# A change to a kernel

A Trainium2 kernel in raw Bass. Each change is traced through the code before it is run; then its result is given, and at the end why.

## The inputs

From the reference program:

~~~python
kernel_name = 'mk_macaron_d2_jaxref_r8_3435a4'
~~~

The reference program's inputs, by name, type and shape:

~~~text
L0_attn_x: float32 [16, 256, 128]
L0_attn_wq: float32 [128, 1024]
L0_attn_wk_down: float32 [128, 64]
L0_attn_wv_down: float32 [128, 64]
L0_attn_wk_up: float32 [32, 128]
L0_attn_wv_up: float32 [32, 128]
L0_attn_wo: float32 [1024, 128]
L0_ffn_router_w: float32 [8, 128]
L0_ffn_expert_fc: float32 [8, 128, 512]
L0_ffn_expert_proj: float32 [8, 128, 512]
L1_attn_Wq: float32 [128, 128]
L1_attn_Wk: float32 [128, 32]
L1_attn_Wv: float32 [128, 32]
L1_attn_Wo: float32 [128, 128]
L1_ffn_router_w: float32 [32, 128]
L1_ffn_router_bias: float32 [32]
L1_ffn_gate_w: float32 [32, 128, 128]
L1_ffn_up_w: float32 [32, 128, 128]
L1_ffn_down_w: float32 [32, 128, 128]
L1_ffn_sgate_w: float32 [512, 128]
L1_ffn_sup_w: float32 [512, 128]
L1_ffn_sdown_w: float32 [128, 512]
~~~

## The kernel

This version passes the check below. Parts that the changes do not touch are left out, as marked.

~~~python
import numpy as np
import concourse.bass as bass
from concourse import mybir
from contextlib import ExitStack
F32, F16, BF16, I32, U32 = (mybir.dt.float32, mybir.dt.float16, mybir.dt.bfloat16, mybir.dt.int32,
                            mybir.dt.uint32)
ALU = mybir.AluOpType
ACT = mybir.ActivationFunctionType
AX = mybir.AxisListType
P = 128
D = 128
TOKENS = 4096
NT = TOKENS // P
# ... lines 14 to 18 left out
LOGSP = 10 * float(np.log(2.0))
# ... lines 20 to 39 left out
class Signal:
    def __init__(self, sem):
        self.sem, self.base = sem, 0
    def at(self, n):
        return self.sem, n + self.base
# ... lines 45 to 58 left out
def wait(eng, signal, n):
    if not is_static(n) or n > 0:
        eng.wait_ge(*signal.at(n))
def build(nc, a, out, phases=None):
    phases = phases or PHASES
    ctx = ExitStack()
    with ctx:
        def sb(name, shape, dt):
            return ctx.enter_context(nc.sbuf_tensor(name, shape, dt))
        def signal(name):
            return Signal(ctx.enter_context(nc.semaphore(name)))
        X = sb("X", [P, NT * D], F32)
# ... lines 71 to 73 left out
        FC = [sb(f"FC{i}", [P, L0.E * 512], F16) for i in range(2)]
        PJ = [sb(f"PJ{i}", [P, L0.E * 512], F16) for i in range(2)]
# ... lines 76 to 83 left out
        IDH = sb("IDH", [P, P], F16)
# ... lines 85 to 99 left out
        BTAB = sb("BTAB", [1, 2 * P], I32)
# ... lines 101 to 107 left out
        def area(shape, dt, start=None):
            if start is not None:
                area_at[0] = start
            n = int(np.prod(shape))
            words = n if dt == F32 else -(-n // 2)
            v = AREA[:, area_at[0]:area_at[0] + words]
            area_at[0] += words
            assert area_at[0] <= AREA_WORDS
            v = v if dt == F32 else v.bitcast(dt)
            if len(shape) == 2:
                v = v.rearrange("p (a b) -> p a b", b=shape[1])
            if len(shape) == 3:
                v = v.rearrange("p (a b c) -> p a b c", b=shape[1], c=shape[2])
            return v
        LNT = area([NT * D], F32, 0)
        LG = area([L1.E * NT], F32, 0)
# ... lines 124 to 142 left out
        NM = area([2, 4], F32)
# ... lines 144 to 148 left out
        WOH = area([HEADS * D], F32)
        WLAT = [area([KV * D], F32) for _ in range(2)]
        WUPS = [area([P], F32) for _ in range(2)]
        WKV = [area([KV * D], F32) for _ in range(2)]
# ... lines 153 to 165 stand in the diff
        PF1 = area([4, 1024], F32)
        PB1 = [area([4, 1024], F16) for _ in range(2)]
        OS = area([16 * 17], F32)
# ... lines 169 to 172 left out
        WST = PF1[:, 0, 0:352 + P]
        STG = area([3, 2048], F32, 7680)
        PS = ctx.enter_context(nc.psum_tensor("PS", [P, 8, 512], F32))
        def banks(b, n=1):
            return PS[:, b:b + n, :].rearrange("p b c -> p (b c)")
# ... lines 178 to 184 left out
        w_hi, w_lo = signal("weights_hi"), signal("weights_lo")
# ... lines 186 to 194 left out
        rt_choice, rt_pos, rt_bex, rt_brow, rt_tab, rt_row = (signal(n) for n in (
            "choices", "positions", "block_experts", "block_expert_row", "block_table", "rows"))
# ... lines 197 to 219 left out
        def setup_sync(sp):
            sp.dma_start(X[:, :].rearrange("p (t d) -> p t d", d=D),
                         a["x"].rearrange("(t p) d -> p t d", p=P)).then_inc(x_loaded.sem, 16)
            sp.dma_start(BIAS[:, :], a["bias"]).then_inc(bias_loaded.sem, 16)
            for n, (src, hi, lo, m) in enumerate(splits):
                if n >= 3:
                    sp.wait_ge(*w_lo.at(n - 2))
                sp.dma_start(STG[:, n % 3, :m], src).then_inc(staged[n % 3].sem, 16)
# ... lines 228 to 236 left out
        def setup_pool(pool):
# ... lines 238 to 245 left out
            nc.gpsimd.affine_select(out=IDF[:, :], in_=IDF[:, :], compare_op=ALU.not_equal, fill=1.0, base=0,
                                    pattern=[[-1, P]], channel_multiplier=1).then_inc(cst_step.sem, 1)
            nc.gpsimd.affine_select(out=TRI[:, :], in_=ONES[:, :], compare_op=ALU.is_gt, fill=0.0, base=0,
                                    pattern=[[1, P]], channel_multiplier=-1).then_inc(consts.sem, 1)
            pool.wait_ge(*cst_step.at(3))
            nc.gpsimd.tensor_copy(IDH[:, :], IDF[:, :]).then_inc(consts.sem, 1)
        def split_scalar(act, first, last):
            for n, (src, hi, lo, m) in list(enumerate(splits))[first:last]:
                act.wait_ge(*staged[n % 3].at(16 * (n // 3 + 1)))
                nc.scalar.activation(hi, STG[:, n % 3, :m], ACT.Copy, scale=SW).then_inc(w_hi.sem, 1)
        def split_vector(dve, first, last):
            for n, (src, hi, lo, m) in list(enumerate(splits))[first:last]:
                dve.wait_ge(*w_hi.at(n + 1))
                nc.vector.scalar_tensor_tensor(out=lo, in0=STG[:, n % 3, :m], scalar=SW, in1=hi,
                                               op0=ALU.mult, op1=ALU.subtract).then_inc(w_lo.sem, 1)
        class Chain:
            def __init__(self, eng, sig, n=0):
                self.eng, self.sig, self.n = eng, sig, n
            def __call__(self, ins):
                self.n += 1
                ins.then_inc(self.sig.sem, 1)
                self.eng.wait_ge(*self.sig.at(self.n))
        def statistics(tile):
            return nc.vector.bn_stats(STAT[:, bass.ds(tile, 1), :].rearrange("p a b -> p (a b)"),
                                      X[:, bass.ds(tile * D, D)]).then_inc(ln_stat.sem, 1)
        def ln_vector(dve, first):
# ... lines 272 to 276 left out
            dve.wait_ge(*ln_stat.at(NT))
# ... lines 278 to 302 left out
            for half in range(2):
                dve.wait_ge(*ln_rstd.at(half + 1))
# ... lines 305 to 311 left out
        def ln_scalar(act):
            def hi(i):
                for u in range(2):
                    g = i * 2 + u
                    act.wait_ge(*ln_norm.at(g + 1))
                    nc.scalar.activation(XH4[:, bass.ds(g * GT, GT), 0, :],
                                         LNT[:, bass.ds(g * GC, GC)].rearrange("p (t d) -> p t d", d=D),
                                         ACT.Copy).then_inc(ln_hi.sem, 1)
            def xt(i):
                for u in range(2):
                    act.wait_ge(*ln_tr.at(i * 2 + u + 1))
                    nc.scalar.activation(XT[:, bass.ds((i * 2 + u) * 2 * GC, 2 * GC)],
                                         banks(u).bitcast(F16), ACT.Copy).then_inc(ln_xt[u].sem, 1)
# ... lines 325 to 381 left out
        def route_part(dve, L, q, link):
            E, K, ET, TQ = L.E, L.K, L.ET, L.tiles
# ... lines 384 to 443 left out
            for k in range(K):
                link(nc.vector.tensor_tensor(PICK[:, :ET], OH[k][:, :ET], SLOT[:, :ET], ALU.mult))
                link(nc.vector.reduce_sum(DST[:, k:m:K], PICK[:, :ET].rearrange("p (e t) -> p t e", t=TQ),
                                          axis=AX.X))
# ... lines 448 to 475 left out
        def route_scalar(act, L):
            if L is L1:
                ex = EX[:, :L.ET]
                for q in range(L.parts):
                    for n, v in enumerate((ex, W4[:, q * L.tiles:(q + 1) * L.tiles, :])):
                        act.wait_ge(*rt_shift.at(2 * q + n + 1))
                        nc.scalar.activation(v, v, ACT.Exp).then_inc(rt_exp.sem, 1)
# ... lines 483 to 537 left out
        def shared_add(dve, g):
            dve.wait_ge(*sh_y.at(g + 1))
            x = X[:, bass.ds(g * GC, GC)]
            nc.vector.scalar_tensor_tensor(out=x, in0=banks(4), scalar=L1.YC, in1=x,
                                           op0=ALU.mult, op1=ALU.add).then_inc(sh_add.sem, 1)
        def shared_group_vector(dve, g):
            for j in range(SC):
# ... lines 545 to 547 left out
                nc.vector.scalar_tensor_tensor(out=HF[:, j % 2, :GC], in0=banks(2 + j % 2),
                                               scalar=L1.SH / (SX * SW),
                                               in1=HA[:, (j % 2) * GC:(j % 2 + 1) * GC],
                                               op0=ALU.mult, op1=ALU.mult).then_inc(sh_h.sem, 1)
# ... lines 552 to 560 left out
        def blocks_sync(sp, L):
# ... lines 562 to 564 left out
            def of_step(parts, s):
                q = s // L.part_steps if is_static(s) else part[0]
                rows = parts[q].rearrange("(n p j) c -> p n (j c)", p=P, j=L.J)
# ... lines 568 to 589 left out
        def blocks_tensor(pe, L):
# ... lines 591 to 634 left out
            def load_experts(s, u):
                src = (BTAB[0:1, s * L.J:(s + 2) * L.J] if is_static(s) else
# ... lines 637 to 652 left out
        def blocks_scalar(act, L):
# ... lines 654 to 660 left out
            def step(s, u):
# ... lines 662 to 674 left out
                nc.scalar.activation(HH[0][:, v, :HCOL], HF[:, v, :HCOL], ACT.Copy).then_inc(bl_hi.sem, 1)
# ... lines 676 to 713 left out
        def combine_pool(pool, L):
            GK = GT * L.K
            for g in range(NG):
# ... lines 717 to 720 left out
                for c in range(GK):
                    nc.gpsimd.indirect_dma_start(
                        out=YG[:, g % 2, c * D:(c + 1) * D], out_offset=None, in_=L.ys[g * GT // L.tiles],
                        in_offset=bass.IndirectOffsetOnAxis(ap=ROW[:, g * GK + c:g * GK + c + 1], axis=0)
                    ).then_inc(cb_got[g % 2].sem, 16)
        def combine_group(dve, L, g, last):
            u, GK = g % 2, GT * L.K
            dve.wait_ge(*cb_got[u].at((g // 2 + 1) * (16 * GK)))
            if L.K == 1:
                x = X[:, g * GC:(g + 1) * GC]
                ins = nc.vector.scalar_tensor_tensor(out=x, in0=YG[:, u, :GC], scalar=L.YC, in1=x, op0=ALU.mult,
                                                     op1=ALU.add)
            else:
                dve.wait_ge(*sh_add.at(g + 1))
                for k in range(L.K):
                    for j in range(GT):
                        t, c = g * GT + j, j * L.K + k
                        x = X[:, t * D:(t + 1) * D]
                        ins = nc.vector.scalar_tensor_tensor(out=x, in0=YG[:, u, c * D:(c + 1) * D],
                                                             scalar=W4[:, t, k:k + 1], in1=x,
                                                             op0=ALU.mult, op1=ALU.add)
# ... lines 742 to 749 left out
        def combine_vector(dve, L, last):
# ... lines 751 to 755 left out
                shared_group_vector(dve, g)
                if g > NG // 2:
                    combine_group(dve, L, g - 1, last)
# ... lines 759 to 768 stand in the diff
             "scores_by_query", "max", "scores_by_key", "exp", "p_hi", "p_lo0", "values"))
        b_pack_k = signal("attn1_k_packed")
        b_plo = [b_plo, signal("attn1_p_lo1")]
        (a_w, a_cst, a_kv, a_kvc, a_prod, a_whi, a_wlo, a_z, a_zhi, a_zlo, a_s, a_mx, a_ex, a_nm, a_tr, a_phi, a_plo,
         a_o, a_ohi, a_olo, a_out, a_add, a_step) = (signal("attn0_" + n) for n in (
             "weights", "constants", "latent_products", "latent_products_read", "head_products", "head_hi",
             "head_lo", "z", "z_hi", "z_lo", "scores", "max", "exp", "normed", "transposed", "p_hi", "p_lo",
             "values", "values_hi", "values_lo", "projected", "added", "steps"))
# ... lines 777 to 784 left out
        def attn0_pool(pool):
# ... lines 786 to 788 left out
            nc.gpsimd.affine_select(out=MASK[:, :], in_=MASKF[:, :], compare_op=ALU.is_ge, fill=-1e30, base=0,
                                    pattern=[[-1, P]], channel_multiplier=1).then_inc(a_cst.sem, 1)
        def attn0_tensor(pe):
# ... lines 792 to 799 left out
            for h in range(HEADS):
                kv = h // (HEADS // KV)
                hs = slice(h * D, (h + 1) * D)
# ... lines 803 to 906 left out
        def attn0_scalar(act):
# ... lines 908 to 912 left out
            for n, w in enumerate((AH, BH)):
                nc.scalar.activation(w[0][:, :], banks(3 + 2 * n, 2), ACT.Copy, scale=SW).then_inc(a_whi.sem, 1)
# ... lines 915 to 921 left out
            def exp(g, u):
# ... lines 923 to 926 left out
                for i in range(2):
                    for q in range(2):
                        o = PF[:, s_par(u), (i * 3 + q) * P:(i * 3 + 2 * q + 1) * P]
                        ins = nc.scalar.activation(o, banks(1 + i)[:, q * P:(2 * q + 1) * P], ACT.Exp,
                                                   bias=NM[:, s_par(u), i * 2 + q:i * 2 + q + 1], scale=SCALE0,
                                                   accum_out=RS[:, s_par(u), i * 2 + q:i * 2 + q + 1])
                ins.then_inc(a_ex.sem, 1)
            def phi(g, u):
# ... lines 935 to 938 left out
                nc.scalar.activation(PTB[0][:, s_par(u), :].rearrange("p (i c) -> p i c", i=2),
                                     PS[:, 3:5, 0:3 * P], ACT.Copy, scale=SP).then_inc(a_phi.sem, 1)
# ... lines 941 to 958 left out
        def attn0_vector(dve, last):
            for n, w in enumerate((AH, BH)):
                dve.wait_ge(*a_whi.at(n + 1))
                nc.vector.scalar_tensor_tensor(out=w[1][:, :], in0=banks(3 + 2 * n, 2), scalar=SW, in1=w[0][:, :],
                                               op0=ALU.mult, op1=ALU.subtract).then_inc(a_wlo.sem, 1)
# ... lines 964 to 969 left out
            def row_max(g, u):
# ... lines 971 to 976 left out
                nc.vector.reduce_max(nm[:, :, 1], PS[:, 1:3, P:3 * P], axis=AX.X).then_inc(a_step.sem, 1)
# ... lines 978 to 990 left out
            def plo(g, u):
# ... lines 992 to 994 left out
                nc.vector.scalar_tensor_tensor(out=PTB[1][:, s_par(u), :].rearrange(two, i=2),
                                               in0=PS[:, 3:5, 0:3 * P], scalar=SP,
                                               in1=PTB[0][:, s_par(u), :].rearrange(two, i=2),
                                               op0=ALU.mult, op1=ALU.subtract).then_inc(a_plo.sem, 1)
            def olo(g, u):
                s = g * 8 + u
                dve.wait_ge(*a_ohi.at(s + 1))
                nc.vector.scalar_tensor_tensor(out=OB[1][:, s_par(u), :], in0=banks(5), scalar=1.0 / SP,
                                               in1=OB[0][:, s_par(u), :], op0=ALU.mult, op1=ALU.subtract
                                               ).then_inc(a_olo.sem, 1)
            def add(g, u):
                dve.wait_ge(*a_out.at(g * 8 + u + 1))
                x = X[:, bass.ds((g * 2 + u // 4) * 2 * D, 2 * D)]
                nc.vector.scalar_tensor_tensor(out=x, in0=banks(6 + u // 4)[:, 0:2 * D], scalar=1.0 / (SX * SW),
                                               in1=x, op0=ALU.mult, op1=ALU.add).then_inc(a_add.sem, 1)
# ... lines 1010 to 1028 left out
        ATTN0_COUNTS = {a_w: 96, a_cst: 3, a_kv: 1, a_kvc: 1, a_prod: 1, a_whi: 2, a_wlo: 2, a_add: BATCH,
                        a_step: 2 * AS}
        ATTN0_COUNTS.update({s: AS for s in (a_z, a_zhi, a_zlo, a_s, a_mx, a_ex, a_nm, a_tr, a_phi, a_plo, a_o,
                                             a_ohi, a_olo, a_out)})
# ... lines 1033 to 1039 stand in the diff
            return not is_static(i) or 0 <= c < NT
        def tile_turns(eng, turn):
            for c in range(-5, 3):
                turn(0, c)
            with eng.Fori(0, (NT - 8) // 8) as i:
                for c in range(3, 11):
                    turn(i, c)
            for c in range(NT - 5, NT + 2):
                turn(0, c)
        def attn1_sync(sp):
            for dst, name in ((WST[:, 0:352], "aqkv"), (WST[:, 352:], "awo"),
                              (COS[:, :, :], "acos"), (SIN[:, :, :], "asin")):
# ... lines 1052 to 1076 stand in the diff
                nc.gpsimd.tensor_tensor(KP[:, :, :, 8:16], k8, KP[:, :, :, 0:8], ALU.subtract
                                        ).then_inc(b_pack_k.sem, 1)
            def pack_q(i, c):
                t = i * 8 + c
                wait(pool, b_q2tr, t - 3)
                carry_wait()
                q8, qp = RF[:, c % 2, 0:P].rearrange("p (h c) -> p h c", c=8), QP[c % 4]
                nc.gpsimd.memset(qp[:, :, 24], 0.0)
                nc.gpsimd.tensor_copy(qp[:, :, 0:8], q8)
                nc.gpsimd.tensor_copy(qp[:, :, 8:16], q8).then_inc(b_pstep.sem, 1)
                wait(pool, b_pstep, 2 * t + 2)
                nc.gpsimd.tensor_tensor(qp[:, :, 16:24], q8, qp[:, :, 0:8], ALU.subtract).then_inc(b_pack.sem, 1)
            def plo(i, c, g):
                wait(pool, b_phi, 4 * (i * 8 + c) + g + 1)
                nc.gpsimd.tensor_tensor(PB1[1][:, g, :], PF1[:, g, :], PB1[0][:, g, :],
                                        ALU.subtract).then_inc(b_plo[1].sem, 1)
            def turn(i, c):
                if tile_exists(i, c + 4):
                    pack_k(i, c + 4)
                if tile_exists(i, c - 1):
                    plo(i, c - 1, 3)
                if tile_exists(i, c + 4):
                    pack_q(i, c + 4)
                if tile_exists(i, c):
                    plo(i, c, 1)
# ... lines 1102 to 1129 stand in the diff
                wait_split(pe, i, c, g)
                if g == 0:
                    wait(pe, b_oc, t)
                for r in range(4):
# ... lines 1134 to 1140 stand in the diff
            def project(i, c):
                t = i * 8 + c
# ... lines 1143 to 1154 stand in the diff
                    if tile_exists(i, c):
                        by_key(i, c, g)
                    if tile_exists(i, c + 2):
                        scores(i, c + 2, g)
                    before = c - 1 if g < 3 else c
                    if tile_exists(i, before):
                        values(i, before, (g - 3) % 4)
                    if g == 0 and tile_exists(i, c + 1):
                        wait(pe, b_m, t + 2)
                        wait(pe, b_q1, t + 3 if tile_exists(i, c + 2) else NT)
                        wait(pe, b_q2, t + 1)
                        q_four(c + 1, b_q2tr)
                    if g == 1 and tile_exists(i, c - 2):
                        wait(pe, b_olo, t - 1)
                        wait(pe, b_oadd, t - 2)
                        for n in range(2):
                            ins = nc.tensor.transpose(banks(7).bitcast(F16)[:, n * P:(n + 1) * P], ONB[n][:, :],
                                                      IDH[:, :])
                        ins.then_inc(b_otr.sem, 1)
                    if g == 1 and tile_exists(i, c + 4):
                        wait(pe, b_pack_k, t + 5)
                        if tile_exists(i, c + 1):
# ... lines 1177 to 1183 stand in the diff
                        wait(pe, b_pack, t + 4)
                        if tile_exists(i, c + 4):
                            wait(pe, b_kt, t + 5)
                        else:
                            wait(pe, b_q2, t + 2)
                        q_four(c + 3, b_q1tr)
                    if g == 3 and tile_exists(i, c - 2):
                        wait(pe, b_ot, t - 1)
                        product3(banks(7)[:, 0:D], [OTB[:, n * P:(n + 1) * P] for n in range(2)],
                                 [AO[n][:, :] for n in range(2)]).then_inc(b_y.sem, 1)
            tile_turns(pe, turn)
        def attn1_scalar(act):
# ... lines 1196 to 1202 stand in the diff
                if tile_exists(i, c - 1):
                    wait_split(act, i, c - 1, g)
                nc.scalar.activation(PF1[:, g, :], banks(4, 2), ACT.Exp, bias=LNSP[:, 0:1],
                                     scale=SCALE1).then_inc(b_exp.sem, 1)
            def phi(i, c, g):
                n = 4 * (i * 8 + c) + g
                wait(act, b_exp, n + 1)
                wait(act, b_pv, n - 3)
                nc.scalar.activation(PB1[0][:, g, :], PF1[:, g, :], ACT.Copy).then_inc(b_phi.sem, 1)
            def turn(i, c):
                t = i * 8 + c
                for g in range(4):
                    if tile_exists(i, c):
                        exp(i, c, g)
                    if g == 0 and tile_exists(i, c - 2):
                        wait(act, b_on, t - 1)
                        wait(act, b_otr, t - 2)
                        nc.scalar.activation(ONB[0][:, :], ON[:, :, :].rearrange("p h c -> p (h c)"), ACT.Copy
# ... lines 1221 to 1228 stand in the diff
                        nc.scalar.activation(OS[:, :], banks(6)[:, 0:272], ACT.Copy).then_inc(b_oc.sem, 1)
                    if g == 3 and tile_exists(i, c + 5):
                        wait(act, b_proj, t + 6)
                        v = VP[:, bass.ds(t + 5, 1), :].rearrange("p t (g c) -> p (t g) c", c=17)
                        nc.scalar.activation(v[:, :, 0:8], banks(0)[:, 320:352].rearrange("p (g c) -> p g c", c=8),
                                             ACT.Copy, scale=1.0 / SW).then_inc(b_vhi.sem, 1)
                    if g == 3 and tile_exists(i, c + 3):
                        wait(act, b_q1tr, t + 4)
                        wait(act, b_s, 4 * t + 8)
                        nc.scalar.activation(QT1[:, (c + 3) % 2, :], bank1[:, 0:512], ACT.Copy
                                             ).then_inc(b_q1.sem, 1)
                    before = c - 1 if g < 1 else c
                    if tile_exists(i, before):
                        phi(i, before, (g - 1) % 4)
            tile_turns(act, turn)
        def attn1_vector(dve, last):
            for n, (w, c, m) in enumerate(((AW, 0, 352), (AO, 352, P))):
# ... lines 1246 to 1252 stand in the diff
                wait(dve, b_pack, t - 1)
                wait(dve, b_rope, t)
                nc.vector.scalar_tensor_tensor(out=RT[:, 0, :], in0=banks(0)[:, 0:160], scalar=1.0 / SW,
                                               in1=COS[:, c % 2, :], op0=ALU.mult, op1=ALU.mult)
                nc.vector.scalar_tensor_tensor(out=RT[:, 1, :], in0=banks(0)[:, 160:320], scalar=1.0 / SW,
                                               in1=SIN[:, c % 2, :], op0=ALU.mult, op1=ALU.mult
                                               ).then_inc(b_rstep.sem, 1)
                vp = VP[:, bass.ds(t, 1), :].rearrange("p t (g c) -> p (t g) c", c=17)
                nc.vector.scalar_tensor_tensor(out=vp[:, :, 9:17],
                                               in0=banks(0)[:, 320:352].rearrange("p (g c) -> p g c", c=8),
                                               scalar=1.0 / SW, in1=vp[:, :, 0:8], op0=ALU.mult,
# ... lines 1264 to 1278 stand in the diff
                                        ALU.subtract).then_inc(b_plo[0].sem, 1)
            def norm(i, c):
                t = i * 8 + c
# ... lines 1282 to 1286 left out
                nc.vector.tensor_tensor(ON[:, :, :], ON[:, :, :], RC[:, :].unsqueeze(2).to_broadcast([P, 16, 8]),
                                        ALU.mult).then_inc(b_on.sem, 1)
            def turn(i, c):
                t = i * 8 + c
                if tile_exists(i, c + 1):
                    wait(dve, b_max, 4 * t + 8)
                    wait(dve, b_q1tr, t + 2)
                    nc.vector.tensor_scalar(QP[(c + 1) % 4][:, :, 24], MX[:, (c + 1) % 2, :], -1.0 / MSCALE, None,
                                            ALU.mult).then_inc(b_m.sem, 1)
# ... lines 1296 to 1303 stand in the diff
                    if g == 0 and tile_exists(i, c + 1):
                        wait(dve, b_q2tr, t + 2)
                        wait(dve, b_st, 4 * t)
                        nc.vector.tensor_copy(QT2[:, (c + 1) % 2, :], bank1[:, 0:512]).then_inc(b_q2.sem, 1)
                    if g == 0 and tile_exists(i, c - 2):
# ... lines 1309 to 1311 left out
                    if g == 0 and tile_exists(i, c - 1):
                        plo(i, c - 1, 2)
                    if g == 2 and tile_exists(i, c - 2):
# ... lines 1315 to 1322 stand in the diff
                    if g == 3 and tile_exists(i, c + 5):
                        rope(i, c + 5)
                    if g == 3 and tile_exists(i, c - 1):
                        wait(dve, b_olo, t - 1)
                        norm(i, c - 1)
                    if g == 3 and tile_exists(i, c - 2):
                        wait(dve, b_y, t - 1)
                        x = X[:, bass.ds((t - 2) * D, D)]
                        nc.vector.scalar_tensor_tensor(out=x, in0=banks(7)[:, 0:D], scalar=1.0 / (SX * SW), in1=x,
                                                       op0=ALU.mult, op1=ALU.add).then_inc(b_oadd.sem, 1)
            tile_turns(dve, turn)
# ... lines 1334 to 1340 stand in the diff
        ATTN1_COUNTS.update({s: 4 * NT for s in (b_s, b_max, b_st, b_exp, b_phi, b_pv)})
        ATTN1_COUNTS.update({s: 2 * NT for s in b_plo})
        def moe_counts(L):
# ... lines 1344 to 1353 left out
            if L is L1:
                c.update({rt_shift: 2 * L.parts, rt_exp: 2 * L.parts, sh_gu: NT, sh_silu: NT, sh_h: NT, sh_hi: NT, sh_lo: NT,
                          sh_y: NG, sh_add: NG, cb_step: 3 * NG})
            return c
        def counts(ph):
# ... lines 1359 to 1363 left out
            if ph == "attn1":
                c.update(ATTN1_COUNTS)
            return c
        every = [s for s in {**LN_COUNTS, **moe_counts(L0), **moe_counts(L1), **ATTN0_COUNTS,
                               **ATTN1_COUNTS}]
        def each_phase(run):
            for s in every:
                s.base = 0
            ready = [(x_loaded.sem, 16)]
            for n, ph in enumerate(phases):
# ... lines 1374 to 1376 left out
                if ph in ("moe0", "moe1"):
                    ready = [(cb_add[u].sem, cb_add[u].base) for u in range(2)]
                if ph == "attn0":
                    ready = [(a_add.sem, a_add.base)]
                if ph == "attn1":
                    ready = [(b_oadd.sem, b_oadd.base)]
# ... lines 1383 to 1385 left out
        def _(sp):
# ... lines 1387 to 1400 left out
            sp.dma_start(out.rearrange("(t p) d -> p t d", p=P),
                         X[:, :].rearrange("p (t d) -> p t d", d=D)).then_inc(written.sem, 16)
# ... lines 1403 to 1466 left out
        def _(pe):
# ... lines 1468 to 1482 left out
                    attn0_tensor(pe)
                if ph == "attn1":
                    attn1_tensor(pe)
# ... lines 1486 to 1504 stand in the diff
        "x": c(np.asarray(v["L0_attn_x"]).reshape(TOKENS, D)),
        "fc": c(np.asarray(fc).transpose(1, 0, 2).reshape(D, -1)),
        "pj": c(np.asarray(pj).reshape(8, D, 4, P).transpose(3, 0, 2, 1).reshape(P, -1)),
        "rw0": c(np.asarray(v["L0_ffn_router_w"]).T),
        "wg": c(np.asarray(v["L1_ffn_gate_w"]).transpose(2, 0, 1).reshape(D, -1)),
        "wu": c(np.asarray(v["L1_ffn_up_w"]).transpose(2, 0, 1).reshape(D, -1)),
        "wd": c(np.asarray(v["L1_ffn_down_w"]).transpose(2, 0, 1).reshape(P, -1)),
        "sg": c(np.asarray(v["L1_ffn_sgate_w"]).T),
        "su": c(np.asarray(v["L1_ffn_sup_w"]).T),
        "sd": c(np.asarray(v["L1_ffn_sdown_w"]).reshape(D, 4, P).transpose(2, 1, 0).reshape(P, -1)),
        "rw1": c(np.asarray(v["L1_ffn_router_w"]).T),
        "bias": c(np.broadcast_to(np.asarray(v["L1_ffn_router_bias"]), (P, 32))),
        "wqT": c(np.asarray(v["L0_attn_wq"]).reshape(D, HEADS, P).transpose(2, 1, 0).reshape(P, -1)),
        "woh": c(np.asarray(v["L0_attn_wo"]).reshape(HEADS, P, D).transpose(1, 0, 2).reshape(P, -1)),
        "wkdT": c(np.asarray(v["L0_attn_wk_down"]).reshape(D, KV, LAT).transpose(2, 1, 0).reshape(LAT, -1)),
        "wvdT": c(np.asarray(v["L0_attn_wv_down"]).reshape(D, KV, LAT).transpose(2, 1, 0).reshape(LAT, -1)),
        "aqkv": c(np.concatenate([aq, ak, swapped(aq), swapped(ak), av], 1)),
        "awo": c(np.asarray(v["L1_attn_Wo"])),
        "acos": cos,
        "asin": sin,
        "wku": c(np.asarray(v["L0_attn_wk_up"])),
        "wvu": c(np.asarray(v["L0_attn_wv_up"])),
    }
def kernel(**inputs):
# ... lines 1529 to 1533 left out
    aps = {n: nc.dram_tensor(f"in_{n}", laid[n].shape, F32, kind="ExternalInput").ap() for n in INS}
# ... lines 1535 to 1537 left out
    return r.results[0]["out"].reshape(16, 256, 128)
~~~

## The check

Each version is built for the chip and then run in the instruction-level simulator with its race detector on. The run must end, and the outputs must be finite and agree with the reference within bounds. A version can fail by a data race, a semaphore race, a deadlock, NaN or inf, wrong values, a read of memory that it has not written, or a refusal by the build. The simulator fills memory that was never written with NaN and refuses most reads of bytes that still belong to an earlier tile. The race detector takes semaphore waits and drains, with what follows from them, as order. Queue order serves between TensorE's matmuls and transposes, except in the row-tile case below; on another engine it does not order a compute instruction's write after an earlier compute instruction's read, whatever the distance. It also counts as data races, when nothing orders them, two engines on one PSUM bank and 32-partition quadrant, reads included; two matmuls from different row tiles of one tiling mode into one bank and quadrant; and two Pool instructions in which different Q7 cores both read or both write the same 16 partitions, the cores being counted from each operand's start partition. A wait on an engine's compute instruction covers its earlier compute instructions. Most reads of SBUF or PSUM bytes last written under another tensor's name are refused, padding included.

## Change 1, to the kernel above

~~~diff
--- before.py
+++ after.py
@@ -153,13 +153,12 @@
         AW = [area([352], F16, 0), area([352], F16)]
         AO = [area([D], F16) for _ in range(2)]
         COS, SIN = (area([2, 160], F32) for _ in range(2))
-        MASKR = area([4], F32)
         LNSP = area([1], F32)
         RT = area([2, 160], F32)
         RF = area([2, 160], F32)
         QP = [area([16, 32], F16) for _ in range(4)]
-        KP = area([4, 4, 32], F16)
-        KTB = area([2, 512], F16)
+        KP = area([4, 2, 32], F16)
+        KT = area([4, 2, 2 * P], F16)
         VP = area([NT, 68], F16)
         QT1, QT2 = (area([2, 512], F16) for _ in range(2))
         MX = area([2, 16], F32)
@@ -759,10 +758,10 @@
             shared_add(dve, NG - 1)
             combine_group(dve, L, NG - 1, last)
         bl_st = [bl_st, signal("block_stored1")]
-        (b_w, b_cst, b_whi, b_wlo, b_kb, b_pstep, b_proj, b_rope, b_vhi, b_vlo, b_pack, b_ktr, b_kt, b_q1tr, b_q1,
+        (b_w, b_cst, b_whi, b_wlo, b_pstep, b_proj, b_rope, b_vhi, b_vlo, b_pack, b_ktr, b_kt, b_q1tr, b_q1,
          b_m, b_q2tr, b_q2, b_oc, b_on, b_ohi, b_olo, b_otr, b_ot, b_y, b_oadd, b_nstep, b_rstep, b_s, b_max, b_st,
          b_exp, b_phi, b_plo, b_pv) = (signal("attn1_" + n) for n in (
-             "weights", "constants", "weights_hi", "weights_lo", "keys_masked", "pack_steps", "projected", "rotated",
+             "weights", "constants", "weights_hi", "weights_lo", "pack_steps", "projected", "rotated",
              "v_hi", "v_lo", "packed", "k_transposed", "k_copied", "q_transposed", "q_copied", "max_written",
              "q_max_transposed", "q_max_copied", "values_copied", "values_normed", "values_hi", "values_lo",
              "values_transposed", "values_t_copied", "output", "added", "norm_steps", "rotation_steps",
@@ -1033,7 +1032,11 @@
         MSCALE = 2.0 ** 14
         SCALE1 = float(D) ** -0.5 / (SX * SX)
         bank1 = banks(1).bitcast(F16)
-        KB = [w[:, :].rearrange("p (r k) -> p r k", r=4) for w in (*FC, *PJ)]
+        def rows(g, odd):
+            n = g % 2 * 2 + odd
+            return slice(32 * n, 32 * (n + 1))
+        def by_group(buf, g):
+            return buf.rearrange("p (a b c d) -> p a c d b", a=2, b=2, c=2)[:, g // 2, g % 2, :, :]
         def wait_split(eng, i, c, g):
             wait(eng, b_plo[g % 2], 2 * (i * 8 + c) + g // 2 + 1)
         def tile_exists(i, c):
@@ -1052,25 +1055,21 @@
                 sp.dma_start(dst, a[name]).then_inc(b_w.sem, 16)
         def attn1_pool(pool):
             pool.wait_ge(*ln_lo.at(NG))
-            for n, (buf, v) in enumerate([(q[:, :, :], 0.0) for q in QP] + [(KP[:, :, :, :], 0.0),
-                                                                            (MASKR[:, :], 1.0), (LNSP, LOGSP)]):
-                nc.gpsimd.memset(buf, v).then_inc(b_cst.sem, 1)
+            for q in QP:
+                nc.gpsimd.memset(q[:, :, :], 0.0).then_inc(b_cst.sem, 1)
+            nc.gpsimd.memset(KP[:, :, :, :], 0.0).then_inc(b_cst.sem, 1)
+            nc.gpsimd.memset(LNSP, LOGSP).then_inc(b_cst.sem, 1)
             ones = VP[:, :, :].rearrange("p t (g c) -> p t g c", c=17)[:, :, :, 8]
             nc.gpsimd.memset(ones, 1.0).then_inc(b_cst.sem, 1)
+            pool.wait_ge(*b_cst.at(7))
+            nc.gpsimd.memset(KP[:, :, :, 24], MSCALE).then_inc(b_cst.sem, 1)
             pool.wait_ge(*b_cst.at(8))
-            nc.gpsimd.memset(KP[:, :, :, 24], MSCALE).then_inc(b_cst.sem, 1)
-            nc.gpsimd.affine_select(out=MASKR[:, :], in_=MASKR[:, :], compare_op=ALU.is_ge, fill=0.0, base=0,
-                                    pattern=[[-32, 4]], channel_multiplier=1).then_inc(b_cst.sem, 1)
-            pool.wait_ge(*b_cst.at(10))
-            nc.gpsimd.affine_select(out=MASKR[:, :], in_=MASKR[:, :], compare_op=ALU.is_ge, fill=0.0, base=31,
-                                    pattern=[[32, 4]], channel_multiplier=-1).then_inc(b_cst.sem, 1)
-            pool.wait_ge(*b_cst.at(11))
             def pack_k(i, c):
                 t = i * 8 + c
                 wait(pool, b_rope, t + 1)
                 wait(pool, b_ktr, t)
                 carry_wait()
-                k8 = RF[:, c % 2, P:160].rearrange("p (g c) -> p g c", c=8).unsqueeze(2).to_broadcast([P, 4, 4, 8])
+                k8 = RF[:, c % 2, P:160].rearrange("p (g c) -> p g c", c=8).unsqueeze(2).to_broadcast([P, 4, 2, 8])
                 nc.gpsimd.tensor_copy(KP[:, :, :, 0:8], k8)
                 nc.gpsimd.tensor_copy(KP[:, :, :, 16:24], k8).then_inc(b_pstep.sem, 1)
                 wait(pool, b_pstep, 2 * t + 1)
@@ -1102,28 +1101,31 @@
             tile_turns(pool, turn)
         def attn1_tensor(pe):
             pe.wait_ge(*b_wlo.at(2))
-            pe.wait_ge(*b_cst.at(11))
+            pe.wait_ge(*b_cst.at(8))
             for u in range(2):
                 pe.wait_ge(*ln_xt[u].at(NG // 2))
             def scores(i, c, g):
                 t = i * 8 + c
                 wait(pe, b_q1, t + 1)
-                wait(pe, b_kb, (i * 4 + c // 2) * 2 + 2)
+                wait(pe, b_kt, (i * 4 + c // 2) * 2 + 2)
                 wait(pe, b_max, 4 * t + g)
-                for rr in range(2):
-                    ins = nc.tensor.matmul(banks(2 + rr), QT1[:, c % 2, g * P:(g + 1) * P],
-                                           KB[c // 2 % 4][:, 2 * rr:2 * rr + 2, g * 256:(g + 1) * 256],
-                                           start=True, stop=True)
+                for half in range(2):
+                    for odd in range(2):
+                        q = (g // 2 * 2 + half) * P
+                        ins = nc.tensor.matmul(banks(2 + odd)[:, half * 256:(half + 1) * 256],
+                                               QT1[rows(g, odd), c % 2, q:q + P], KT[rows(g, odd), c // 2 % 4, g // 2, :],
+                                               start=True, stop=True)
                 ins.then_inc(b_s.sem, 1)
             def by_key(i, c, g):
                 t = i * 8 + c
                 wait(pe, b_q2, t + 1)
                 wait(pe, b_exp, 4 * t + g)
+                q = g // 2 * 2 * P
                 for k in range(2):
-                    for r in range(4):
-                        ins = nc.tensor.matmul(banks(4 + k)[:, r * P:(r + 1) * P],
-                                               KB[c // 2 % 4][:, r, g * 256 + k * P:g * 256 + (k + 1) * P],
-                                               QT2[:, c % 2, g * P:(g + 1) * P], start=True, stop=True)
+                    for odd in range(2):
+                        ins = nc.tensor.matmul(banks(4 + odd)[:, k * 256:(k + 1) * 256],
+                                               KT[rows(g, odd), c // 2 % 4, g // 2, k * P:(k + 1) * P],
+                                               QT2[rows(g, odd), c % 2, q:q + 2 * P], start=True, stop=True)
                 ins.then_inc(b_st.sem, 1)
             def values(i, c, g):
                 t = i * 8 + c
@@ -1134,7 +1136,8 @@
                     o = (4 * g + r) * 17
                     for k in range(2):
                         v = VP[:, bass.ds(i * 8 + c // 2 * 2 + k, 1), g * 17:(g + 1) * 17].rearrange("p a c -> p (a c)")
-                        p = [PB1[n][:, g, (k * 4 + r) * P:(k * 4 + r + 1) * P] for n in range(2)]
+                        at = (r % 2 * 4 + k * 2 + r // 2) * P
+                        p = [PB1[n][:, g, at:at + P] for n in range(2)]
                         nc.tensor.matmul(banks(6)[:, o:o + 17], p[0], v, start=k == 0, stop=False)
                         ins = nc.tensor.matmul(banks(6)[:, o:o + 9], p[1], v[:, 0:9], start=False, stop=k == 1)
                 ins.then_inc(b_pv.sem, 1)
@@ -1143,12 +1146,11 @@
                 wait(pe, b_vlo, t)
                 x = [XT[:, bass.ds((i * 2 + c // 4) * 2 * GC + n * GC + c % 4 * P, P)] for n in range(2)]
                 product3(banks(0)[:, 0:352], x, [AW[n][:, :] for n in range(2)]).then_inc(b_proj.sem, 1)
-            def four(src, sig):
-                for g in range(4):
-                    ins = nc.tensor.transpose(bank1[:, g * P:(g + 1) * P], src(g), IDH[:, :])
+            def q_four(c, sig):
+                for n in range(4):
+                    ins = nc.tensor.transpose(bank1[:, n * P:(n + 1) * P],
+                                              QP[c % 4][:, 4 * n:4 * n + 4, :].rearrange("p r c -> p (r c)"), IDH[:, :])
                 ins.then_inc(sig.sem, 1)
-            def q_four(c, sig):
-                four(lambda g: QP[c % 4][:, 4 * g:4 * g + 4, :].rearrange("p r c -> p (r c)"), sig)
             def turn(i, c):
                 t = i * 8 + c
                 for g in range(4):
@@ -1177,7 +1179,11 @@
                             wait(pe, b_q2, t + 2)
                         else:
                             wait(pe, b_q1, t + 3)
-                        four(lambda g: KP[:, g, :, :].rearrange("p r c -> p (r c)"), b_ktr)
+                        for n in range(2):
+                            ins = nc.tensor.transpose(bank1[:, n * P:(n + 1) * P],
+                                                      KP[:, 2 * n:2 * n + 2, :, :].rearrange("p g r c -> p (g r c)"),
+                                                      IDH[:, :])
+                        ins.then_inc(b_ktr.sem, 1)
                     if g == 2 and tile_exists(i, c + 5):
                         project(i, c + 5)
                     if g == 2 and tile_exists(i, c + 3):
@@ -1196,7 +1202,7 @@
             act.wait_ge(*b_w.at(64))
             for n, (w, c, m) in enumerate(((AW, 0, 352), (AO, 352, P))):
                 nc.scalar.activation(w[0][:, :], WST[:, c:c + m], ACT.Copy, scale=SW).then_inc(b_whi.sem, 1)
-            act.wait_ge(*b_cst.at(11))
+            act.wait_ge(*b_cst.at(8))
             def exp(i, c, g):
                 n = 4 * (i * 8 + c) + g
                 wait(act, b_st, n + 1)
@@ -1221,8 +1227,10 @@
                                              ).then_inc(b_ohi.sem, 1)
                     if g == 2 and tile_exists(i, c + 4):
                         wait(act, b_ktr, t + 5)
-                        wait(act, b_kb, t + 3)
-                        nc.scalar.activation(KTB[:, c % 2, :], bank1[:, 0:512], ACT.Copy).then_inc(b_kt.sem, 1)
+                        wait(act, b_st, 4 * (2 * (i * 4 + (c + 4) // 2) - 5))
+                        nc.scalar.activation(KT[:, (c + 4) // 2 % 4, :, c % 2 * P:(c % 2 + 1) * P],
+                                             bank1[:, 0:256].rearrange("p (g k) -> p g k", g=2), ACT.Copy
+                                             ).then_inc(b_kt.sem, 1)
                     if g == 3 and tile_exists(i, c - 1):
                         wait(act, b_pv, 4 * t)
                         wait(act, b_on, t - 1)
@@ -1246,7 +1254,7 @@
                 dve.wait_ge(*b_whi.at(n + 1))
                 nc.vector.scalar_tensor_tensor(out=w[1][:, :], in0=WST[:, c:c + m], scalar=SW, in1=w[0][:, :],
                                                op0=ALU.mult, op1=ALU.subtract).then_inc(b_wlo.sem, 1)
-            dve.wait_ge(*b_cst.at(11))
+            dve.wait_ge(*b_cst.at(8))
             def rope(i, c):
                 t = i * 8 + c
                 wait(dve, b_vhi, t + 1)
@@ -1264,15 +1272,6 @@
                                                op1=ALU.subtract).then_inc(b_vlo.sem, 1)
                 wait(dve, b_rstep, t + 1)
                 nc.vector.tensor_tensor(RF[:, c % 2, :], RT[:, 0, :], RT[:, 1, :], ALU.add).then_inc(b_rope.sem, 1)
-            def masks(i, c):
-                wait(dve, b_kt, i * 8 + c + 1)
-                wait(dve, b_st, 4 * (2 * (i * 4 + c // 2) - 5))
-                kb = KB[c // 2 % 4].rearrange("p r (g k) -> p r g k", g=4)
-                for r in range(4):
-                    ins = nc.vector.tensor_scalar(kb[:, r, :, c % 2 * P:(c % 2 + 1) * P],
-                                                  KTB[:, c % 2, :].rearrange("p (g k) -> p g k", g=4),
-                                                  MASKR[:, r:r + 1], None, ALU.mult)
-                ins.then_inc(b_kb.sem, 1)
             def plo(i, c, g):
                 wait(dve, b_phi, 4 * (i * 8 + c) + g + 1)
                 nc.vector.tensor_tensor(PB1[1][:, g, :], PF1[:, g, :], PB1[0][:, g, :],
@@ -1296,8 +1295,8 @@
                 for g in range(4):
                     if tile_exists(i, c + 2):
                         wait(dve, b_s, 4 * t + g + 9)
-                        nc.vector.reduce_max(MX[:, c % 2, 4 * g:4 * g + 4],
-                                             PS[:, 2:4, :].rearrange("p b (r k) -> p (b r) k", k=256), axis=AX.X
+                        nc.vector.reduce_max(by_group(MX[:, c % 2, :], g),
+                                             PS[:, 2:4, :].rearrange("p b (r k) -> p b r k", k=256), axis=AX.X
                                              ).then_inc(b_max.sem, 1)
                     if g == 1 and tile_exists(i, c):
                         plo(i, c, 0)
@@ -1315,8 +1314,6 @@
                         wait(dve, b_otr, t - 1)
                         wait(dve, b_y, t - 2)
                         nc.vector.tensor_copy(OTB[:, :], banks(7).bitcast(F16)[:, 0:2 * P]).then_inc(b_ot.sem, 1)
-                    if g == 2 and tile_exists(i, c + 4):
-                        masks(i, c + 4)
                     if g == 1 and not last and tile_exists(i, c - 3):
                         wait(dve, b_oadd, t - 2)
                         statistics(t - 3)
@@ -1334,7 +1331,7 @@
             if not last:
                 dve.wait_ge(*b_oadd.at(NT))
                 statistics(NT - 1)
-        ATTN1_COUNTS = {b_w: 64, b_cst: 11, b_whi: 2, b_wlo: 2, b_kb: NT, b_pack_k: NT, b_pstep: 2 * NT}
+        ATTN1_COUNTS = {b_w: 64, b_cst: 8, b_whi: 2, b_wlo: 2, b_pack_k: NT, b_pstep: 2 * NT}
         ATTN1_COUNTS.update({s: NT for s in (b_proj, b_rope, b_vhi, b_vlo, b_pack, b_ktr, b_kt, b_q1tr, b_q1, b_m,
                                              b_q2tr, b_q2, b_oc, b_on, b_ohi, b_olo, b_otr, b_ot, b_y, b_oadd,
                                              b_nstep, b_rstep)})
@@ -1486,19 +1483,23 @@
             each_phase(run)
 INS = ["x", "fc", "pj", "rw0", "wg", "wu", "wd", "sg", "su", "sd", "rw1", "bias", "wqT", "woh", "wkdT", "wvdT", "wku", "wvu",
        "aqkv", "awo", "acos", "asin"]
+def query_order(x):
+    return x.reshape(-1, 2, 2, 2, 2, 8).transpose(0, 1, 3, 2, 4, 5).reshape(x.shape)
 def rotation():
     inv = (1.0 / np.float32(10000.0) ** (np.arange(0, D, 2, dtype=np.float32) / np.float32(D))).astype(np.float32)
     ang = np.arange(256, dtype=np.float32)[:, None] * inv[None, :]
     ang = np.concatenate([ang] + [ang[:, :4]] * 4, 1)
     cos = np.repeat(np.cos(ang), 2, 1)
     sin = np.stack([-np.sin(ang), np.sin(ang)], -1).reshape(256, 160)
-    return [np.ascontiguousarray(x.astype(np.float32).reshape(2, P, 160).transpose(1, 0, 2)) for x in (cos, sin)]
+    return [np.ascontiguousarray(np.concatenate([query_order(x[:, :D]), x[:, D:]], 1).astype(np.float32)
+                                 .reshape(2, P, 160).transpose(1, 0, 2)) for x in (cos, sin)]
 def layout(v):
     def c(x):
         return np.ascontiguousarray(x)
     def swapped(w):
         return w.reshape(D, -1, 2)[:, :, ::-1].reshape(w.shape)
     aq, ak, av = (np.asarray(v["L1_attn_W" + n]) for n in "qkv")
+    aq = query_order(aq)
     cos, sin = rotation()
     fc, pj = v["L0_ffn_expert_fc"], v["L0_ffn_expert_proj"]
     return {
~~~

### Trace

1. The diff, in order.
   - Area: MASKR goes, KP becomes [4,2,32], KTB becomes KT [4,2,256]; later offsets move.
   - Signals: `b_kb` goes.
   - KB (views of FC/PJ) goes; `rows` and `by_group` arrive.
   - Pool constants: `b_cst` ends at 8 instead of 11; `pack_k` broadcasts to two copies.
   - PE: scores (banks 2, 3), by_key (banks 4, 5), values offsets, q_four, K transposes into bank 1.
   - ACT: K copy writes KT directly and waits on `b_st`.
   - DVE: `masks` goes; `reduce_max` output is reordered.
   - Counts: `b_cst: 8`, no `b_kb`.
   - Host: `query_order` on `aq`, cos and sin.

2. Space. MASKR 4 + KP 256 + KTB 512 = 772 words give way to KP 128 + KT 1024 = 1152 words. Growth is 380 words, 1520 bytes. `assert area_at[0] <= AREA_WORDS` applies, but AREA_WORDS and lines 169 to 172 are left out, so no total can be formed. Printed attn1 allocations run to 14545 words through OS. The suspicion stays small and open.

3. Constants. Four QP memsets, KP, LNSP and the ones of VP make 7. Pool waits for 7, then writes KP column 24 with MSCALE (8), then waits for 8. PE, ACT and DVE wait for 8, and the count table says 8. KP column 24 is written after the zeroing memset completes. Closed.

4. Head order. `query_order` takes the head bits (a,b,c,d), with g=2a+b and r=2c+d, to position 8a+4c+2b+d. `q_four` block n holds positions 4n to 4n+3, so n=2a+c and the 32-row strip is 2b+d. Scores read `rows(g, odd)` = strip 2b+odd and block `g // 2 * 2 + half`, hence d=odd, c=half. For g=1, odd=0, half=1: strip 2, block 1, position 6, bits a=0,c=1,b=1,d=0, original head 4·1+2=6. It matches. Cos and sin take the same permutation on the first 128 columns. Pairs stay adjacent within eight channels, so `swapped(aq)` still agrees.

5. Keys. K transpose n takes KP groups 2n, 2n+1 with two copies each: 2·2·32=128 rows, with strip g%2·2+copy, in bank1 columns n·128. The ACT copy views `bank1[:, 0:256]` as [P,2,128] into `KT[:, slot, :, c%2*P:...]`. KT[rows(g,odd), slot, g//2] is therefore key group g, 256 keys wide. Shapes agree.

6. Is the maximum stored at the right head? Bank 2+odd, half·256 holds r=2·half+odd. `reduce_max` reads [P, odd, half, 256]. `by_group` views 16 positions with strides 8,4,2,1, and selecting g//2 and g%2 leaves (d, b) with strides (1,4), that is (odd, half). It then feeds `QP[...][:, :, 24]` in position order. Closed by the view itself.

7. Values. by_key puts (odd, k, half) at odd·512+k·256+half·128, because QT2 columns q to q+256 are blocks 2a and 2a+1. `at = (r % 2 * 4 + k * 2 + r // 2) * P` gives the same: r=3, k=1 gives 7·128=896=512+256+128. Output column `(4 * g + r) * 17` is the original head order, so AO needs no permutation.

8. Row tiles. The Trainium skill's PSUM page warns that different row tiles must not write one bank at once. In scores with g=0, strip 0 writes only bank 2 and strip 1 only bank 3; with g=1 strips 2 and 3 write those same banks. Does something separate them? `wait(pe, b_max, 4 * t + g)` requires the reduction of the previous group, which waited on `b_s`. From g=3 of tile t-1 to g=0 of tile t the wait is 4t. Within a group both halves into a bank share one strip. by_key has the same layout with `wait(pe, b_exp, 4 * t + g)`. No pair is left unordered.

9. `start=True` on the second half clears bits in the bank while the first half's data stands; the skill says bits are cleared, not data. Nothing accumulates there, so the first 256 columns survive.

10. Operand legality. Strips start at 0, 32, 64 and 96 with 32 partitions, the same in both operands. The Trainium skill's TensorE page lists these four row positions. Outputs start at partition 0, are 256 columns fp32 wide, and lie inside a bank. Whether the builder derives the position at 96 unaided is not shown.

11. KT reuse. Tile T=c+4, pair p=T//2, slot p%4. The prior users are tiles 2p-8 and 2p-7; the last by_key brings `b_st` to 4(2p-6). The wait is 4(2p-5), stronger. For T=0, p=0 it is negative and static, so skipped; for T=8, p=4 it is 12, while by_key of tile 1 ends at 8. In the loop at i=0, c=3: p=3, value 4. Last, T=31: p=15, value 100. Scores of the replaced tiles precede by_key on PE, so the same wait covers them.

12. Read after write. Scores wait `b_kt` at 2p+2, both tiles of the pair. At turn c even, tile c+2 needs the copy of tile c+3, made by ACT at turn c-1, g=2, after the PE transpose at turn c-1, g=1. The wait for 4(2p-5) at turn c≥2p-4 asks for tile 2p-6, a past PE turn. No cycle appears. by_key(c) follows scores(c) by two turns, so its KT bytes are written.

13. Bank 1. K transposes wait `b_q2` t+2 or `b_q1` t+3; the next `q_four` waits `b_kt` t+5 or `b_q2` t+2, which still means the bank has been read. The order stands without KTB.

14. Waits lost with `masks`: `b_kt` and `b_st` on DVE, `b_kb` on ACT. QT2 writes keep `wait(dve, b_st, 4 * t)`. MX[(c+1)%2], read by the `tensor_scalar`, is rewritten a turn later; meanwhile DVE waits `b_q2tr` t+2, which PE raises only after `b_m` t+2. The `b_kb` wait on ACT guarded only KTB. FC and PJ merely lose a user.

15. Moved area. KT lies at words 2913 to 3937, inside LNT. ACT waits `b_cst` 8, which Pool reaches after `ln_lo` at NG, so the normalisation's readers are done. WST moves from 5701 to 6081; the wait before `attn1_sync` is left out and undecided.

16. Weighing. Layout, counts and waits agree. The riskiest new access is the ACT write into a KT slot that PE read, closed by the `b_st` wait; the row-tile banks are closed by `b_max` and `b_exp`. Unprinted AREA_WORDS and the builder's handling of partition 96 remain. The forecast is a pass.

Verdict before the run: it passes the check (chance of passing: 77 in 100).

### Result

The version passed the check. It also gave the right result on a Trainium2 chip.

## Why change 1 passed

A near version failed with a data race:

~~~text
PsumBankConflict: PSUM bank conflict (core 0): DVE READ(PS) and the earlier PE WRITE(PS) both use PSUM bank 2, partitions 0-31, and nothing orders them: the earlier instruction is PE instruction #8820 and engine DVE is only synchronized with PE instructions through #8815.
Prior Instruction I-22608 :  PE Matmult out=[dt.float32@PS_set+1408:[[4096, 128], [1, 128]]] in=[dt.float16@AREA_set+9282:[[30720, 32], [1, 128]], dt.float16@FC0_set+128:[[4096, 32], [1, 128]]] start_tensor_calc=True stop_tensor_calc=True tile_size=(32, 128) tile_position=(0, 0) 
[cut]
~~~

From that version to this one (the hunks that bear on the fault; 10 others are left out):

~~~diff
--- before.py
+++ after.py
@@ -1107,7 +1110,10 @@
                 wait(pe, b_kt, (i * 4 + c // 2) * 2 + 2)
                 wait(pe, b_max, 4 * t + g)
-                for r in range(4):
-                    ins = nc.tensor.matmul(banks(2 + r)[:, 0:256], QT1[rows(r), c % 2, g * P:(g + 1) * P],
-                                           KT[rows(r), c // 2 % 4, g, :], start=True, stop=True)
+                for half in range(2):
+                    for odd in range(2):
+                        q = (g // 2 * 2 + half) * P
+                        ins = nc.tensor.matmul(banks(2 + odd)[:, half * 256:(half + 1) * 256],
+                                               QT1[rows(g, odd), c % 2, q:q + P], KT[rows(g, odd), c // 2 % 4, g // 2, :],
+                                               start=True, stop=True)
                 ins.then_inc(b_s.sem, 1)
             def by_key(i, c, g):
@@ -1115,9 +1121,10 @@
                 wait(pe, b_q2, t + 1)
                 wait(pe, b_exp, 4 * t + g)
+                q = g // 2 * 2 * P
                 for k in range(2):
-                    for r in range(4):
-                        ins = nc.tensor.matmul(banks(2 + r)[:, (2 + k) * P:(3 + k) * P],
-                                               KT[rows(r), c // 2 % 4, g, k * P:(k + 1) * P],
-                                               QT2[rows(r), c % 2, g * P:(g + 1) * P], start=True, stop=True)
+                    for odd in range(2):
+                        ins = nc.tensor.matmul(banks(4 + odd)[:, k * 256:(k + 1) * 256],
+                                               KT[rows(g, odd), c // 2 % 4, g // 2, k * P:(k + 1) * P],
+                                               QT2[rows(g, odd), c % 2, q:q + 2 * P], start=True, stop=True)
                 ins.then_inc(b_st.sem, 1)
             def values(i, c, g):
@@ -1198,5 +1209,5 @@
                 if tile_exists(i, c - 1):
                     wait_split(act, i, c - 1, g)
-                nc.scalar.activation(PF1[:, g, :].rearrange("p (r k) -> p r k", r=4), PS[:, 2:6, 256:512], ACT.Exp, bias=LNSP[:, 0:1],
+                nc.scalar.activation(PF1[:, g, :], banks(4, 2), ACT.Exp, bias=LNSP[:, 0:1],
                                      scale=SCALE1).then_inc(b_exp.sem, 1)
             def phi(i, c, g):
@@ -1285,6 +1296,6 @@
                     if tile_exists(i, c + 2):
                         wait(dve, b_s, 4 * t + g + 9)
-                        nc.vector.reduce_max(MX[:, c % 2, 4 * g:4 * g + 4],
-                                             PS[:, 2:6, 0:256], axis=AX.X
+                        nc.vector.reduce_max(by_group(MX[:, c % 2, :], g),
+                                             PS[:, 2:4, :].rearrange("p b (r k) -> p b r k", k=256), axis=AX.X
                                              ).then_inc(b_max.sem, 1)
                     if g == 1 and tile_exists(i, c):
~~~

The riskiest point is bank sharing between the score products and the by-key products. Here scores go to `banks(2 + odd)`, read by `reduce_max` on `PS[:, 2:4, :]`. By-key products go to `banks(4 + odd)`, read by `exp` through `banks(4, 2)`. Each pair of banks has one writer and one reader: scores wait on `b_max` and by_key on `b_exp`, while `reduce_max` waits on `b_s` and `exp` on `b_st`, so they are ordered both ways.

The near version put scores in `banks(2 + r)[:, 0:256]` and by_key in `banks(2 + r)[:, (2 + k) * P:(3 + k) * P]` of the same banks. Its by_key waits on `b_exp`, not on `b_max`, so nothing held it behind the maximum's read. The message fits: offset 1408 is 1024 + 384, bank 2 from column 384, which is k=1, r=0. That is the fifth by_key matmul, and #8820 is five past #8815, likely the last score matmul. The DVE reader is not named; likely it is `reduce_max` on `PS[:, 2:6, 0:256]`. Disjoint columns do not help: the check counts bank and quadrant, and the Trainium skill's PSUM page says the same of the chip. Row tiles are safe too: within a group each bank has one strip, and the same two waits separate groups.

The trace in hindsight. The deciding step is 8: it puts each strip of a group in its own bank and closes successive groups with `b_max` and `b_exp`. It argued row tiles only. The near version's hazard, PE writing a bank that DVE reads, is closed by the same waits plus the split into banks 2–3 and 4–5, which step 1 lists but no step argues. Steps 2 and 15 rest on left-out lines: AREA_WORDS, the readers of LNT behind `ln_lo`, and the wait before the WST load. The result settles the space, and the tile position at partition 96 that step 10 left open. It also bears out the KT slot wait of step 11.

To carry over. When matmul outputs are moved between PSUM banks, list for every bank all writers and readers on each engine and find the wait or drain that orders each pair on different engines, and each pair of matmuls from different row tiles of one tiling mode, that shares a bank and quadrant; for such pairs disjoint columns are not enough.
